# A change to a kernel

A Trainium2 kernel in Tile for eight cores. Each change is traced through the code before it is run; then its result is given, and at the end why.

## The inputs

From the reference program:

~~~python
kernel_name = 'mk_xattn_seq_d2_seqx_r4_2eff22'
~~~

The reference program's inputs, by name, type and shape, before any split over the cores:

~~~text
x: bfloat16 [64, 256, 256]
ctx_1024: bfloat16 [64, 77, 256]
L0_xattn_trans_W: bfloat16 [512, 256]
L0_xattn_trans_b: bfloat16 [256]
L1_xattn_Wq: bfloat16 [3, 256, 256]
L1_xattn_bq: bfloat16 [3, 256]
L1_xattn_Wk: bfloat16 [3, 256, 256]
L1_xattn_bk: bfloat16 [3, 256]
L1_xattn_Wv: bfloat16 [3, 256, 256]
L1_xattn_bv: bfloat16 [3, 256]
L1_xattn_gamma: bfloat16 [3, 256]
L1_xattn_beta: bfloat16 [3, 256]
L1_xattn_Wff: bfloat16 [3, 256, 256]
L1_xattn_bff: bfloat16 [3, 256]
~~~

## The kernel

This version passes the check below.

~~~python
from concourse import bass, mybir
from concourse.masks import make_identity
F32, BF16 = mybir.dt.float32, mybir.dt.bfloat16
AF, ALU, AX = mybir.ActivationFunctionType, mybir.AluOpType, mybir.AxisListType
B, S, T, D = 8, 256, 77, 256
H, DH, L = 4, 64, 3
G, GB = 4, 2
GT = GB * S
TP = 80
EO, SO = 264, 400
def input_shard_spec():
    c = (("core_a", "core_b", "hbm"), None, None)
    return {"x": c, "ctx_1024": c}
class Builder:
    def __init__(self, tc, ins, outs):
        self.tc, self.nc, self.ins, self.outs = tc, tc.nc, ins, outs
    def setup(self, cst):
        nc, ins = self.nc, self.ins
        self.ident = cst.tile([128, 128], BF16, name="ident")
        make_identity(nc, self.ident[:])
        self.W0 = cst.tile([128, 4, D], BF16, name="W0")
        self.rows = rows = cst.tile([32, 128], BF16, name="rows")
        self.w = {}
        for n in ("Wq", "Wk", "Wv", "Wff"):
            self.w[n] = cst.tile([128, L, 2, D], BF16, name="w" + n)
        self.vb = cst.tile([128, L, D], BF16, name="vb")
        self.onecol = cst.tile([128, 1], BF16, name="onecol")
        nc.vector.memset(self.onecol[:], 1.0)
        self.V = [cst.tile([128, 4, H, DH + 1], BF16, name=f"V{i}") for i in range(6)]
        for v in self.V:
            nc.gpsimd.memset(v[:, :, :, DH:], 1.0)
        self.onerow = cst.tile([128, 128], BF16, name="onerow")
        nc.vector.memset(self.vb[:], 0.0)
        nc.gpsimd.memset(self.onerow[:], 0.0)
        nc.gpsimd.memset(self.onerow[0:1, :], 1.0)
        self.cols = cst.tile([128, 32], F32, name="cols")
        self.xt, self.ct = [], []
        for g in range(G):
            self.xt.append(cst.tile([128, 4, D], BF16, name=f"xt{g}"))
            self.ct.append(cst.tile([T, GB, D], BF16, name=f"ct{g}"))
        def load_x(g):
            nc.sync.dma_start(out=self.ct[g][:], in_=ins["ctx_1024"][GB * g:GB * g + GB].rearrange("b t d -> t b d"))
            nc.sync.dma_start(out=self.xt[g][:], in_=ins["x"][GB * g:GB * g + GB].rearrange("b (j p) d -> p (b j) d", p=128))
        nc.scalar.dma_start(out=self.xt[0][:, 0:2], in_=ins["x"][0:1].rearrange("b (j p) d -> p (b j) d", p=128))
        nc.sync.dma_start(out=self.ct[0][:], in_=ins["ctx_1024"][0:GB].rearrange("b t d -> t b d"))
        nc.sync.dma_start(out=self.xt[0][:, 2:4], in_=ins["x"][1:2].rearrange("b (j p) d -> p (b j) d", p=128))
        nc.sync.dma_start(out=self.W0[:], in_=ins["L0_xattn_trans_W"].rearrange("(k p) n -> p k n", p=128))
        nc.gpsimd.dma_start(out=rows[0:2, :], in_=ins["L0_xattn_trans_b"].rearrange("(m p) -> m p", p=128))
        for i, n in enumerate(("bq", "bk", "gamma", "beta", "bff")):
            nc.gpsimd.dma_start(out=rows[2 + 6 * i:8 + 6 * i, :], in_=ins["L1_xattn_" + n].rearrange("l (m p) -> (l m) p", p=128))
        nc.gpsimd.dma_start(out=self.vb[0:1], in_=ins["L1_xattn_bv"].rearrange("(o l) d -> o l d", o=1))
        for l in range(L):
            for n in ("Wq", "Wk", "Wv", "Wff"):
                nc.sync.dma_start(out=self.w[n][:, l], in_=ins["L1_xattn_" + n][l].rearrange("(k p) n -> p k n", p=128))
            if l < G - 1:
                load_x(l + 1)
    def setup_cols(self):
        nc, rows = self.nc, self.rows
        ps = self.psm.tile([128, 32], BF16, tag="mm", name="psr")
        nc.tensor.transpose(ps[:], rows[:], self.ident[0:32, 0:32])
        nc.vector.tensor_copy(self.cols[:], ps[:])
    def col(self, n, l, m):
        base = {"b0": 0, "bq": 2, "bk": 8, "gamma": 14, "beta": 20, "bff": 26}[n] + 2 * l + m
        return self.cols[:, base:base + 1]
    def mm(self, shape, dt=F32):
        return self.psm.tile(shape, dt, tag="mm", name="ps")
    def stage0(self, g):
        nc, wk = self.nc, self.wk
        xt, ct = self.xt[g], self.ct[g]
        ps = self.mm([128, 2, GT], BF16)
        for j in range(4):
            for k in range(2):
                nc.tensor.transpose(ps[:, k, j * 128:(j + 1) * 128], xt[:, j, k * 128:(k + 1) * 128], self.ident[:])
        xT = wk.tile([128, 2, GT], BF16, name="xT")
        nc.vector.tensor_copy(xT[:], ps[:])
        yield
        ps = self.mm([128, 2, GB, TP], BF16)
        for b in range(GB):
            for k in range(2):
                nc.tensor.transpose(ps[:, k, b, 0:T], ct[:, b, k * 128:(k + 1) * 128], self.ident[0:T, 0:T])
        cT = self.we.tile([128, 2, GB, TP], BF16, name="cT")
        nc.vector.tensor_copy(cT[:, :, :, 0:T], ps[:, :, :, 0:T])
        yield
        pss = self.mm([128, 5, T])
        for j in range(4):
            for k in range(2):
                nc.tensor.matmul(pss[:, j], lhsT=xT[:, k, j * 128:(j + 1) * 128], rhs=cT[:, k, j // 2, 0:T], start=k == 0, stop=k == 1)
        for b in range(GB):
            for k in range(2):
                nc.tensor.matmul(pss[0:T, 4, b:b + 1], lhsT=cT[:, k, b, 0:T], rhs=self.onecol[:], start=k == 0, stop=k == 1)
        nc.vector.tensor_copy(self.csums[:, GB * g:GB * g + GB], pss[0:T, 4, 0:GB])
        nmx = wk.tile([128, 4], F32, name="nmx")
        nc.vector.tensor_reduce(nmx[:], pss[:, 0:4], axis=AX.X, op=ALU.max, negate=True)
        p0 = wk.tile([128, 4, T], BF16, name="p0")
        sm = wk.tile([128, 4], F32, name="sm")
        for j in range(4):
            nc.scalar.activation(p0[:, j], pss[:, j], AF.Exp, bias=nmx[:, j:j + 1], accum_out=sm[:, j:j + 1])
        yield
        psw = self.mm([T, GB, D])
        for b in range(GB):
            for k in range(2):
                nc.tensor.matmul(psw[:, b], lhsT=cT[:, k, b, 0:T], rhs=self.W0[:, 2 + k], start=k == 0, stop=k == 1)
        cw = wk.tile([T, GB, D], BF16, name="cw")
        nc.vector.tensor_copy(cw[:], psw[:])
        yield
        rs = wk.tile([128, 4], F32, name="rs0")
        nc.vector.reciprocal(rs[:], sm[:])
        p0n = wk.tile([128, 4, T], BF16, name="p0n")
        nc.vector.tensor_tensor(p0n[:], p0[:], rs[:].unsqueeze(2).to_broadcast([128, 4, T]), op=ALU.mult)
        ps = self.mm([T, 4, 128], BF16)
        for j in range(4):
            nc.tensor.transpose(ps[:, j], p0n[:, j], self.ident[:])
        pT = wk.tile([T, 4 * 128], BF16, name="pT")
        nc.scalar.copy(pT[:], ps[:].rearrange("p a b -> p (a b)"))
        yield
        if g == 0:
            self.setup_cols()
        E = self.we.tile([128, 2, GT], BF16, name="E")
        for m in range(2):
            ph = self.mm([128, GT])
            for k in range(2):
                nc.tensor.matmul(ph[:], lhsT=self.W0[:, k, m * 128:(m + 1) * 128], rhs=xT[:, k], start=k == 0, stop=False)
            for b in range(GB):
                nc.tensor.matmul(ph[:, b * S:(b + 1) * S], lhsT=cw[:, b, m * 128:(m + 1) * 128], rhs=pT[:, b * S:(b + 1) * S],
                                 start=False, stop=b == GB - 1)
            th = wk.tile([128, GT], BF16, name="th")
            nc.scalar.activation(th[:], ph[:], AF.Tanh, bias=self.col("b0", 0, m))
            nc.gpsimd.tensor_tensor(E[:, m], th[:], xT[:, m], op=ALU.add)
            yield
        self.E[g], self.cT[g] = E, cT
    def layer(self, g, l):
        nc, wk = self.nc, self.wk
        E, cT = self.E[g], self.cT[g]
        cross = l == 0
        nkt = 1 if cross else 2
        kw = T if cross else 128
        nt = GB * nkt
        tok = lambda k, t: (cT[:, k, t, 0:T] if cross else E[:, k, t * 128:(t + 1) * 128])
        QT = wk.tile([128, 2, GT], BF16, name="QT")
        KT = wk.tile([128, 2, GT], BF16, name="KT")
        kn = GB * T if cross else GT
        for m in range(2):
            ps = self.mm([128, GT])
            for k in range(2):
                nc.tensor.matmul(ps[:], lhsT=self.w["Wq"][:, l, k, m * 128:(m + 1) * 128], rhs=E[:, k], start=k == 0, stop=k == 1)
            nc.scalar.activation(QT[:, m], ps[:], AF.Relu, bias=self.col("bq", l, m))
            yield
            ps = self.mm([128, GT])
            for k in range(2):
                nc.tensor.matmul(ps[:, 0:kn], lhsT=self.w["Wk"][:, l, k, m * 128:(m + 1) * 128],
                                 rhs=cT[:, k, :, 0:T] if cross else E[:, k], start=k == 0, stop=k == 1)
            nc.vector.tensor_scalar(KT[:, m, 0:kn], ps[:, 0:kn], self.col("bk", l, m), 0.0, op0=ALU.add, op1=ALU.max)
            yield
        V = self.V[(g * L + l) % len(self.V)]
        for t in range(0, nt, 2):
            ps = self.mm([128, 2, D])
            for i in range(2):
                for k in range(2):
                    nc.tensor.matmul(ps[0:kw, i], lhsT=tok(k, t + i), rhs=self.w["Wv"][:, l, k], start=k == 0, stop=False)
                nc.tensor.matmul(ps[0:kw, i], lhsT=self.onerow[:, 0:kw], rhs=self.vb[:, l], start=False, stop=True)
            nc.scalar.activation(V[0:kw, t:t + 2, :, 0:DH], ps[0:kw].rearrange("p t (h d) -> p t h d", h=H), AF.Relu)
            yield
        P = []
        for b in range(GB):
            for kt in range(nkt):
                ko = b * T if cross else b * S + kt * 128
                pt = self.wp.tile([128, 2, 2, S], BF16, name="pt")
                pS = [self.pss.tile([128, 2, S], F32, name="pS") for _ in range(2)]
                for h in range(H):
                    hb, hs = h % 2, h // 2
                    nc.tensor.matmul(pS[hb][0:kw, hs], lhsT=KT[hb * 64:hb * 64 + 64, hs, ko:ko + kw],
                                     rhs=QT[hb * 64:hb * 64 + 64, hs, b * S:(b + 1) * S], start=True, stop=True)
                for hb in range(2):
                    nc.scalar.activation(pt[0:kw, hb], pS[hb][0:kw], AF.Exp, scale=0.125)
                P.append(pt)
                yield
        st = wk.tile([128, 4, 6], F32, name="st")
        mv = wk.tile([128, 4, 2], F32, name="mv")
        t2 = wk.tile([128, 4, D], BF16, name="t2")
        for b in range(GB):
            i0 = (g * L + l) * 4 + 2 * b
            r = self.rs[:, i0:i0 + 2, :]
            pO = self.pso.tile([128, 2, 512], F32, name="pO")
            pE = pO[:, :, EO:EO + D // 2].bitcast(BF16)
            for i in range(2):
                t = 2 * b + i
                for k in range(2):
                    nc.tensor.transpose(pE[:, i, k * 128:(k + 1) * 128], E[:, k, t * 128:(t + 1) * 128], self.ident[:])
                for k in range(2):
                    nc.tensor.matmul(pO[:, i, SO:SO + 1], lhsT=E[:, k, t * 128:(t + 1) * 128], rhs=self.onecol[:], start=k == 0, stop=k == 1)
                for h in range(H):
                    for kt in range(nkt):
                        nc.tensor.matmul(pO[:, i, h * (DH + 1):(h + 1) * (DH + 1)], lhsT=P[b * nkt + kt][0:kw, h % 2, h // 2, i * 128:(i + 1) * 128],
                                         rhs=V[0:kw, b * nkt + kt, h], start=kt == 0, stop=kt == nkt - 1)
            o4 = pO[:, :, 0:H * (DH + 1)].rearrange("p i (h e) -> p i h e", h=H)
            nc.vector.reciprocal(r, o4[:, :, :, DH])
            t1 = wk.tile([128, 2, H, DH], F32, name="t1")
            nc.vector.tensor_tensor(t1[:], o4[:, :, :, 0:DH], r.unsqueeze(3).to_broadcast([128, 2, H, DH]), op=ALU.mult)
            nc.vector.tensor_tensor(t2[:, 2 * b:2 * b + 2], t1[:].rearrange("p i h d -> p i (h d)"), pE, op=ALU.add)
            nc.vector.tensor_copy(self.sums[:, i0:i0 + 2], pO[:, :, SO])
            for t in (2 * b, 2 * b + 1):
                nc.vector.bn_stats(st[:, t], t2[:, t])
                nc.vector.bn_aggr(mv[:, t], st[:, t])
            yield
        sd = wk.tile([128, 4], F32, name="sd")
        nc.vector.tensor_scalar(sd[:], mv[:, :, 1], D / (D - 1.0), None, op0=ALU.mult)
        nc.gpsimd.tensor_tensor(sd[:], sd[:], self.half[:], op=ALU.pow)
        rstd = wk.tile([128, 4], F32, name="rstd")
        nc.vector.tensor_scalar(rstd[:], sd[:], 1e-8, None, op0=ALU.add)
        nc.vector.reciprocal(rstd[:], rstd[:])
        nmr = wk.tile([128, 4], F32, name="nmr")
        nc.vector.scalar_tensor_tensor(nmr[:], mv[:, :, 0], -1.0, rstd[:], op0=ALU.mult, op1=ALU.mult)
        xh = wk.tile([128, 4, D], BF16, name="xh")
        for t in range(4):
            nc.gpsimd.tensor_scalar(xh[:, t], t2[:, t], rstd[:, t:t + 1], nmr[:, t:t + 1], op0=ALU.mult, op1=ALU.add)
        yield
        yield
        psX = self.mm([128, 2, GT], BF16)
        for t in range(4):
            for k in range(2):
                nc.tensor.transpose(psX[:, k, t * 128:(t + 1) * 128], xh[:, t, k * 128:(k + 1) * 128], self.ident[:])
        E1 = wk.tile([128, 2, GT], BF16, name="E1")
        for k in range(2):
            nc.vector.tensor_scalar(E1[:, k], psX[:, k], self.col("gamma", l, k), self.col("beta", l, k), op0=ALU.mult, op1=ALU.add)
        yield
        E2 = self.we.tile([128, 2, GT], BF16, name="E")
        for m in range(2):
            ps = self.mm([128, GT])
            for k in range(2):
                nc.tensor.matmul(ps[:], lhsT=self.w["Wff"][:, l, k, m * 128:(m + 1) * 128], rhs=E1[:, k], start=k == 0, stop=k == 1)
            y = wk.tile([128, GT], BF16, name="y")
            nc.scalar.activation(y[:], ps[:], AF.Identity, bias=self.col("bff", l, m))
            y2 = wk.tile([128, GT], BF16, name="y2")
            nc.vector.tensor_scalar(y2[:], y[:], 0.2, None, op0=ALU.mult)
            nc.vector.tensor_tensor(y2[:], y2[:], y[:], op=ALU.max)
            nc.gpsimd.tensor_tensor(E2[:, m], y2[:], E1[:, m], op=ALU.add)
            yield
        self.E[g] = E2
    def group(self, g):
        yield from self.stage0(g)
        for l in range(L):
            yield from self.layer(g, l)
        self.finish_group(g, self.E[g])
    def run(self, off):
        todo = sorted((k + off * g, g) for g in range(G) for k in range(200))
        its = [self.group(g) for g in range(G)]
        for _, g in todo:
            if its[g] is not None and next(its[g], "end") == "end":
                its[g] = None
    def finish_group(self, g, E):
        nc, wk, tc = self.nc, self.wk, self.tc
        psE = self.mm([128, 4, D], BF16)
        for t in range(4):
            for k in range(2):
                nc.tensor.transpose(psE[:, t, k * 128:(k + 1) * 128], E[:, k, t * 128:(t + 1) * 128], self.ident[:])
        mine, every = self.mine[g], self.every[g]
        nc.scalar.copy(mine[:], psE[:].rearrange("p t d -> p (t d)"))
        with tc.collective(replica_groups=[list(range(8))], shared_outs=[every[:]], sems=1) as cc:
            (recv,) = cc.sems
            n = cc.remote_dma_broadcast_einops(every[:], mine[:], remote_sem=recv, repeat="R p f -> S p R f")
            cc.wait_inc(recv, n, acquire=[every[:]])
        dst = self.outs[0].rearrange("(r g b) (j p) d -> g p r (b j) d", r=8, g=G, p=128)[g]
        for r in range(8):
            nc.sync.dma_start(out=dst[:, r], in_=every[:, r].rearrange("p (t d) -> p t d", t=4))
def kernel(tc, ins, outs):
    nc = tc.nc
    bl = Builder(tc, ins, outs)
    with (
        tc.sbuf_pool(name="cst", bufs=1) as cst,
        tc.sbuf_pool(name="wk", bufs=3) as wk,
        tc.sbuf_pool(name="wp", bufs=8) as wp,
        tc.sbuf_pool(name="we", bufs=6) as we,
        tc.psum_pool(name="psm", bufs=3) as psm,
        tc.psum_pool(name="pss", bufs=3) as pss,
        tc.psum_pool(name="pso", bufs=1) as pso,
    ):
        bl.wk, bl.wp, bl.we, bl.psm, bl.pss, bl.pso = wk, wp, we, psm, pss, pso
        bl.mine = [cst.tile([128, 4 * D], BF16, name=f"mine{g}") for g in range(G)]
        bl.every = [cst.tile([128, 8, 4 * D], BF16, name=f"every{g}") for g in range(G)]
        bl.rs = cst.tile([128, G * L * 4, H], F32, name="rsall")
        bl.sums = cst.tile([128, G * L * 4], F32, name="sums")
        bl.csums = cst.tile([T, B], F32, name="csums")
        bl.half = cst.tile([128, 4], F32, name="half")
        nc.gpsimd.memset(bl.half[:], 0.5)
        bl.setup(cst)
        bl.E, bl.cT = [None] * G, [None] * G
        bl.run(6)
~~~

## The check

Each version is built for the chip and then run in the instruction-level simulator with its race detector on. The run must end, and the outputs must be finite and agree with the reference within bounds. A version can fail by a data race, a semaphore race, a deadlock, NaN or inf, wrong values, a read of memory that it has not written, or a refusal by the build. The simulator fills memory that was never written with NaN and refuses most reads of bytes that still belong to an earlier tile. Tile gives a tile its slot at its first write; tiles of one tag take their slots in the order in which the code first writes them, while other ready work may be reordered; a deadlock over slots is found when the kernel is built.

## Change 1, to the kernel above

~~~diff
--- before.py
+++ after.py
@@ -7,6 +7,7 @@
 G, GB = 4, 2
 GT = GB * S
 TP = 80
+NEG = -4294967295.0
 EO, SO = 264, 400
 def input_shard_spec():
     c = (("core_a", "core_b", "hbm"), None, None)
@@ -26,7 +27,7 @@
         self.vb = cst.tile([128, L, D], BF16, name="vb")
         self.onecol = cst.tile([128, 1], BF16, name="onecol")
         nc.vector.memset(self.onecol[:], 1.0)
-        self.V = [cst.tile([128, 4, H, DH + 1], BF16, name=f"V{i}") for i in range(6)]
+        self.V = [cst.tile([128, 4, H, DH + 1], BF16, name=f"V{i}") for i in range(G)]
         for v in self.V:
             nc.gpsimd.memset(v[:, :, :, DH:], 1.0)
         self.onerow = cst.tile([128, 128], BF16, name="onerow")
@@ -128,7 +129,41 @@
             nc.gpsimd.tensor_tensor(E[:, m], th[:], xT[:, m], op=ALU.add)
             yield
         self.E[g], self.cT[g] = E, cT
-    def layer(self, g, l):
+    def safe_probs(self, b, QT, KT, kw, nkt, keys):
+        nc, sf = self.nc, self.sf
+        nk = kw * nkt
+        ko = b * nk
+        pm = self.mm([128, S])
+        for k in range(2):
+            nc.tensor.matmul(pm[:, 0:nk], lhsT=self.ones[:], rhs=keys(k), start=k == 0, stop=k == 1)
+        km = sf.tile([128, S], F32, name="km")
+        nc.vector.tensor_scalar(km[:, 0:nk], pm[:, 0:nk], 0.0, None, op0=ALU.not_equal)
+        kn = sf.tile([128, S], F32, name="kn")
+        nc.vector.tensor_scalar(kn[:, 0:nk], pm[:, 0:nk], 0.0, 8.0 * NEG, op0=ALU.is_equal, op1=ALU.mult)
+        pts = [self.wp.tile([128, 2, 2, S], BF16, name="pt") for _ in range(nkt)]
+        for i in range(2):
+            for hb in range(2):
+                ps = self.mm([128, 2, S])
+                for hs in range(2):
+                    q0 = b * S + i * 128
+                    nc.tensor.matmul(ps[:, hs, 0:nk], lhsT=QT[hb * 64:hb * 64 + 64, hs, q0:q0 + 128],
+                                     rhs=KT[hb * 64:hb * 64 + 64, hs, ko:ko + nk], start=True, stop=True)
+                sc = sf.tile([128, 2, S], F32, name="sc")
+                bc = lambda a: a[:, 0:nk].unsqueeze(1).to_broadcast([128, 2, nk])
+                nc.vector.tensor_tensor(sc[:, :, 0:nk], ps[:, :, 0:nk], bc(km), op=ALU.mult)
+                nc.vector.tensor_tensor(sc[:, :, 0:nk], sc[:, :, 0:nk], bc(kn), op=ALU.add)
+                mx = sf.tile([128, 2], F32, name="mx")
+                nc.vector.tensor_reduce(mx[:], sc[:, :, 0:nk], axis=AX.X, op=ALU.max)
+                pq = sf.tile([128, 2, S], BF16, name="pq")
+                nc.vector.tensor_tensor(sc[:, :, 0:nk], sc[:, :, 0:nk], mx[:].unsqueeze(2).to_broadcast([128, 2, nk]), op=ALU.subtract)
+                nc.scalar.activation(pq[:, :, 0:nk], sc[:, :, 0:nk], AF.Exp, scale=0.125)
+                for kt in range(nkt):
+                    pp = self.mm([128, 2, 128], BF16)
+                    for hs in range(2):
+                        nc.tensor.transpose(pp[0:kw, hs], pq[:, hs, kt * kw:(kt + 1) * kw], self.ident[:])
+                    nc.vector.tensor_copy(pts[kt][0:kw, hb, :, i * 128:(i + 1) * 128], pp[0:kw])
+        return pts
+    def layer(self, g, l, safe):
         nc, wk = self.nc, self.wk
         E, cT = self.E[g], self.cT[g]
         cross = l == 0
@@ -151,7 +186,7 @@
                                  rhs=cT[:, k, :, 0:T] if cross else E[:, k], start=k == 0, stop=k == 1)
             nc.vector.tensor_scalar(KT[:, m, 0:kn], ps[:, 0:kn], self.col("bk", l, m), 0.0, op0=ALU.add, op1=ALU.max)
             yield
-        V = self.V[(g * L + l) % len(self.V)]
+        V = self.V[g]
         for t in range(0, nt, 2):
             ps = self.mm([128, 2, D])
             for i in range(2):
@@ -161,7 +196,9 @@
             nc.scalar.activation(V[0:kw, t:t + 2, :, 0:DH], ps[0:kw].rearrange("p t (h d) -> p t h d", h=H), AF.Relu)
             yield
         P = []
-        for b in range(GB):
+        for b in range(GB if safe else 0):
+            P += self.safe_probs(b, QT, KT, kw, nkt, lambda k: cT[:, k, b, 0:T] if cross else E[:, k, b * S:(b + 1) * S])
+        for b in range(0 if safe else GB):
             for kt in range(nkt):
                 ko = b * T if cross else b * S + kt * 128
                 pt = self.wp.tile([128, 2, 2, S], BF16, name="pt")
@@ -194,6 +231,10 @@
                                          rhs=V[0:kw, b * nkt + kt, h], start=kt == 0, stop=kt == nkt - 1)
             o4 = pO[:, :, 0:H * (DH + 1)].rearrange("p i (h e) -> p i h e", h=H)
             nc.vector.reciprocal(r, o4[:, :, :, DH])
+            if safe:
+                mq = wk.tile([128, 2], F32, name="mq")
+                nc.vector.tensor_scalar(mq[:], pO[:, :, SO], 0.0, None, op0=ALU.not_equal)
+                nc.vector.tensor_tensor(r, r, mq[:].unsqueeze(2).to_broadcast([128, 2, H]), op=ALU.mult)
             t1 = wk.tile([128, 2, H, DH], F32, name="t1")
             nc.vector.tensor_tensor(t1[:], o4[:, :, :, 0:DH], r.unsqueeze(3).to_broadcast([128, 2, H, DH]), op=ALU.mult)
             nc.vector.tensor_tensor(t2[:, 2 * b:2 * b + 2], t1[:].rearrange("p i h d -> p i (h d)"), pE, op=ALU.add)
@@ -236,32 +277,55 @@
             nc.gpsimd.tensor_tensor(E2[:, m], y2[:], E1[:, m], op=ALU.add)
             yield
         self.E[g] = E2
-    def group(self, g):
+    def group(self, g, safe=False):
         yield from self.stage0(g)
         for l in range(L):
-            yield from self.layer(g, l)
-        self.finish_group(g, self.E[g])
+            yield from self.layer(g, l, safe)
+        self.finish_group(g, self.E[g], safe)
+    def flag(self):
+        nc, wk = self.nc, self.wk
+        ck = wk.tile([128, 3], F32, name="ck")
+        rs = self.rs[:].rearrange("p a h -> p (a h)")
+        nc.vector.tensor_reduce(ck[:, 0:1], rs, axis=AX.X, op=ALU.min)
+        nc.vector.tensor_reduce(ck[:, 1:2], rs, axis=AX.X, op=ALU.max)
+        nc.vector.tensor_reduce(ck[:, 2:3], self.sums[:], axis=AX.X, op=ALU.min, apply_absolute_value=True)
+        nc.vector.tensor_scalar(ck[:, 0:1], ck[:, 0:1], 1e-30, None, op0=ALU.is_gt)
+        nc.vector.tensor_scalar(ck[:, 1:2], ck[:, 1:2], 1e30, None, op0=ALU.is_lt)
+        nc.vector.tensor_scalar(ck[:, 2:3], ck[:, 2:3], 0.0, None, op0=ALU.is_gt)
+        nc.vector.tensor_reduce(ck[:, 0:1], ck[:], axis=AX.X, op=ALU.min)
+        nc.vector.tensor_scalar(self.mine[G - 1][:, 4 * D:4 * D + 1], ck[:, 0:1], -1.0, 1.0, op0=ALU.mult, op1=ALU.add)
+    def any_flag(self):
+        nc, wk = self.nc, self.wk
+        fl = wk.tile([128, 1], BF16, name="fl")
+        nc.vector.tensor_reduce(fl[:], self.every[G - 1][:, :, 4 * D], axis=AX.X, op=ALU.max)
+        ps = self.mm([1, 1])
+        nc.tensor.matmul(ps[:], lhsT=fl[:], rhs=self.onecol[:], start=True, stop=True)
+        cnt = wk.tile([1, 1], mybir.dt.int32, name="cnt")
+        nc.vector.tensor_copy(cnt[:], ps[:])
+        return nc.values_load(cnt[0:1, 0:1], min_val=0, max_val=128)
     def run(self, off):
         todo = sorted((k + off * g, g) for g in range(G) for k in range(200))
         its = [self.group(g) for g in range(G)]
         for _, g in todo:
             if its[g] is not None and next(its[g], "end") == "end":
                 its[g] = None
-    def finish_group(self, g, E):
+    def finish_group(self, g, E, safe):
         nc, wk, tc = self.nc, self.wk, self.tc
         psE = self.mm([128, 4, D], BF16)
         for t in range(4):
             for k in range(2):
                 nc.tensor.transpose(psE[:, t, k * 128:(k + 1) * 128], E[:, k, t * 128:(t + 1) * 128], self.ident[:])
         mine, every = self.mine[g], self.every[g]
-        nc.scalar.copy(mine[:], psE[:].rearrange("p t d -> p (t d)"))
+        if g == G - 1 and not safe:
+            self.flag()
+        nc.scalar.copy(mine[:, 0:4 * D], psE[:].rearrange("p t d -> p (t d)"))
         with tc.collective(replica_groups=[list(range(8))], shared_outs=[every[:]], sems=1) as cc:
             (recv,) = cc.sems
             n = cc.remote_dma_broadcast_einops(every[:], mine[:], remote_sem=recv, repeat="R p f -> S p R f")
             cc.wait_inc(recv, n, acquire=[every[:]])
         dst = self.outs[0].rearrange("(r g b) (j p) d -> g p r (b j) d", r=8, g=G, p=128)[g]
         for r in range(8):
-            nc.sync.dma_start(out=dst[:, r], in_=every[:, r].rearrange("p (t d) -> p t d", t=4))
+            nc.sync.dma_start(out=dst[:, r], in_=every[:, r, 0:4 * D].rearrange("p (t d) -> p t d", t=4))
 def kernel(tc, ins, outs):
     nc = tc.nc
     bl = Builder(tc, ins, outs)
@@ -275,13 +339,24 @@
         tc.psum_pool(name="pso", bufs=1) as pso,
     ):
         bl.wk, bl.wp, bl.we, bl.psm, bl.pss, bl.pso = wk, wp, we, psm, pss, pso
-        bl.mine = [cst.tile([128, 4 * D], BF16, name=f"mine{g}") for g in range(G)]
-        bl.every = [cst.tile([128, 8, 4 * D], BF16, name=f"every{g}") for g in range(G)]
+        fw = [4 * D + (2 if g == G - 1 else 0) for g in range(G)]
+        bl.mine = [cst.tile([128, fw[g]], BF16, name=f"mine{g}") for g in range(G)]
+        bl.every = [cst.tile([128, 8, fw[g]], BF16, name=f"every{g}") for g in range(G)]
         bl.rs = cst.tile([128, G * L * 4, H], F32, name="rsall")
-        bl.sums = cst.tile([128, G * L * 4], F32, name="sums")
-        bl.csums = cst.tile([T, B], F32, name="csums")
+        bl.sums = cst.tile([128, G * L * 4 + B], F32, name="sums")
+        nc.vector.memset(bl.sums[:, G * L * 4:], 1.0)
+        bl.csums = bl.sums[0:T, G * L * 4:]
+        nc.vector.memset(bl.mine[G - 1][:, 4 * D:], 0.0)
+        bl.ones = cst.tile([128, 128], BF16, name="ones")
+        nc.gpsimd.memset(bl.ones[:], 1.0)
         bl.half = cst.tile([128, 4], F32, name="half")
         nc.gpsimd.memset(bl.half[:], 0.5)
         bl.setup(cst)
         bl.E, bl.cT = [None] * G, [None] * G
         bl.run(6)
+        with tc.If(bl.any_flag() > 0):
+            with tc.sbuf_pool(name="sf", bufs=1) as sf:
+                bl.sf = sf
+                for g in range(G):
+                    for _ in bl.group(g, safe=True):
+                        pass
~~~

### Trace

1. Hunks in order.
- `NEG` is a Python constant.
- `V` goes from 6 tiles to `G` = 4, indexed `V[g]`.
- New `safe_probs` uses PSUM tag "mm", `pt` of `wp`, and a new pool `sf` with tags km, kn, sc, mx, pq. `layer` takes `safe`.
- The probability loop splits on `safe`. `mq` joins `wk`.
- `flag` and `any_flag` add `ck`, `fl`, `cnt` to `wk`, read `rs`, `sums` and `every[3]`, and write column 1024 of `mine[3]`.
- `finish_group` calls `flag`, copies into `mine[:, 0:4 * D]`, and stores `every[:, r, 0:4 * D]`.
- `mine[3]` and `every[3]` widen to 1026 elements. `csums` becomes a view of `sums`, now 56 wide. `ones` is new.
- A `tc.If` holds a second pass over the groups, with `sf` open inside the other pools.

2. `V = self.V[g]`: does layer 1 overwrite values that layer 0 still reads? Group 0 uses V0 three times. The ACT write of layer 1 is a write after the layer 0 matmul reads of the same tile, which Tile tracks. Layer 1 needs E from layer 0 anyway, and the ones column at DH is never overwritten. Layer 0 writes partitions 0:77 and tiles 0..1; layer 1 writes 0:128 and tiles 0..3, then reads just those. Nothing is stale.

3. Is everything that `flag` reads written? `rs` is [128,48,4], with `i0 = (g * L + l) * 4 + 2 * b`. First trip 0..1; g=1, l=1, b=0 gives 16..17; last, g=3, l=2, b=1, gives 46..47. `sums[:, 0:48]` is covered likewise. Columns 48:56 are memset to 1.0 on all partitions before `csums` writes 0:77, so partitions 77..127 hold 1.0. Group 3 starts 18 ticks after group 0 with an equal number of yields, so its finish is traced last. All earlier writes precede the read in code.

4. Column 1024 of `mine[3]`: the memset writes 1024:1026, then `flag` writes 1024, and ACT writes 0:1024. All 1026 elements are written before the broadcast. `every[3]` is [128,8,1026], which matches "S p R f". The reduce in `any_flag` comes after the acquire of `every[:]`. The flags reach all eight cores, so all cores count the same value and branch alike.

5. `any_flag`: `fl` [128,1] bf16 as lhsT and `onecol` [128,1] give a [1,1] result in PSUM; VectorE copies it to int32 in SBUF. The maximum count is 128, equal to `max_val`. A max reduction to bf16 sums nothing. For ordinary data `rs` is a reciprocal of a sum of exponentials that are at least 1, and a token sum of exactly 0 is unlikely. The branch is then probably skipped, but it is still built.

6. Operands in `safe_probs`: `pm[:, 0:nk]` is at most 256 fp32. `ps` [128,2,256] fp32 is 2048 bytes, one bank. Its two start groups are each a single complete matmul on disjoint columns, so the second clearing bits loses no partial sum. Each `tensor_tensor` has at most one PSUM input, within the Trainium skill's PSUM page rule of one PSUM tensor input for VectorE. `pp` is bf16, and the [128,kw] slice transposes to [kw,128], also for kw = 77. No GpSimd instruction touches PSUM. Legal as printed.

7. Slots in the branch: `psm` has 3 slots. `pm` ends after kn, `ps` after the first multiply, `pp` after its copy. `pt` needs 2 to 4 tiles of 8. With one `sf` buffer, km of b=1 waits for the last use of km of b=0, which never waits on b=1. The next sc waits on the activation, and the next pq on transposes already issued in code order. No cycle follows. PSUM banks remain 3 + 3 + 2 = 8.

8. SBUF space: does the new pool fit? Sizes per partition, each tile rounded to 32 bytes.
- `cst`: ident 256, W0 2048, rows 256, w 12288, vb 1536, onecol 32: 16416. V 4 × 2080 = 8320: 24736. onerow 256, cols 128: 25120. xt 8192, ct 4096: 37408. mine 3 × 2048 + 2080: 45632. every 3 × 16384 + 16416: 111200. rs 768, sums 224, ones 256, half 32: 112480.
- `wk`, one set: xT 2048, nmx 32, p0 640, sm 32, cw 1024, rs0 32, p0n 640, pT 1024, th 1024 make 6496. QT and KT 4096, st 96, mv 32, t2 2048, t1 2048, sd, rstd and nmr 96, xh 2048, E1 2048, y 1024, y2 1024 make 21056. mq, ck, fl and cnt add 128: 21184. Three sets: 63552.
- `wp`: 8 × 2048 = 16384. `we`: 6 × (640 + 2048) = 16128.
- These sum to 208544.
- `sf`: km 1024, kn 1024, sc 2 × 256 × 4 = 2048, mx 32, pq 1024: 5152.
- Total 213696.

9. The limit: the Trainium skill's SBUF page gives 224 KiB active less 16 KiB of descriptor scratch, about 208 KiB, or 212992 bytes. The new total exceeds it by 704 bytes. As a check, the earlier version has V at 12480, mine 8192, every 65536, sums 192, csums 32 and no ones: `cst` 116320. With `wk` 3 × 21056 = 63168, `wp` 16384 and `we` 16128 it totals 212000, which fits by 992 bytes. The same count therefore agrees with the passing code.

10. Can another pool's bytes serve `sf`? `with tc.sbuf_pool(name="sf", bufs=1)` is nested in the `with` that holds cst, wk, wp and we, and the branch uses all of them. Nothing has been given back. If the once-allocated tags ck, fl and cnt took one slot each, 192 bytes would be saved, still 512 over. Only with small tiles not rounded at all does the total fall: about 738 in `wk`, 74 in `cst` and 24 in `mx`, giving 212860, which would fit by 132 bytes. The finding leans on the rounding.

11. Remaining places: DMA stores `every[:, r, 0:4 * D]` as 1024 contiguous elements, the right width. The second write of `outs` lies in the branch, after the first in code. `mq` [128,2] broadcasts to [128,2,4], matching `r`. Whether a collective inside `tc.If` is accepted is not shown by the printed lines.

12. Weighing: values, PSUM banks, slots and order close. The riskiest new data access, `every[G - 1][:, :, 4 * D]`, closes on `acquire=[every[:]]`. What remains is the `sf` pool, which takes the padded SBUF total to 213696 against 212992. A build refusal for lack of space comes before any run and is the likeliest first failure, with doubt left by the 704-byte margin and the rounding of small tiles.

Verdict before the run: the build refuses it (chance of passing: 42 in 100).

### Result

The version was refused by the build.

~~~text
ValueError: Not enough space for pool "sf" with 5.03125 kb per partition, max_allocated=0 in MemoryType.SB. There was 4.1875 kb per partition left
Pool allocated at kernel.py:383
~~~

## Trying a fix

Steps 8 and 9 found this: `sf` wants 5.03125 kb, their 5152 bytes. Only 4.1875 kb, or 4288 bytes, remain, so it is 864 short, not 704. Placing `sc` in the slots of `t1` in `wk`, also 2048 bytes, frees enough without touching the passes' buffering.

~~~diff
--- before.py
+++ after.py
@@ -149,5 +149,5 @@
                     nc.tensor.matmul(ps[:, hs, 0:nk], lhsT=QT[hb * 64:hb * 64 + 64, hs, q0:q0 + 128],
                                      rhs=KT[hb * 64:hb * 64 + 64, hs, ko:ko + nk], start=True, stop=True)
-                sc = sf.tile([128, 2, S], F32, name="sc")
+                sc = self.wk.tile([128, 2, S], F32, name="t1")
                 bc = lambda a: a[:, 0:nk].unsqueeze(1).to_broadcast([128, 2, nk])
                 nc.vector.tensor_tensor(sc[:, :, 0:nk], ps[:, :, 0:nk], bc(km), op=ALU.mult)
~~~

Pool `sf` falls to 1024 + 1024 + 32 + 1024 = 3104 bytes, under 4288, and `wk` does not grow: `t1` is already 2048 bytes, and `E` shares slots by name in the same way. Each `sc` ends with its activation, before the `t1` tiles of the layer are written, so three slots make no cycle. The remaining risk is a fault that the refusal hid, chiefly the collectives inside `tc.If` or the load of the flag. Chance of passing: 75 in 100.

The patched version passed the check.

The run confirms that the pools now fit, that the collectives in `tc.If` and the flag load build, and that the version passes the check; it does not show that the branch was taken, and the patched version was not run on a chip. The patch cures the shortage and keeps all of the change. It gives up only the separate space of `sc`, whose writes now wait for uses of `t1` slots. No printed place needs the same mend.

## Why change 1 failed

The rule, which the message shows, is that a pool must fit in what the open pools leave. `sf` is nested inside the `with` that still holds `cst`, `wk`, `wp` and `we`, so nothing is given back first. Before the change no such pool was opened. Cutting `V` to `G` tiles freed 4160 bytes, which the wider and new tiles and the branch needed and more.

On a chip. The build refuses this version, so no program exists and nothing reaches a chip.

The trace in hindsight. The verdict was right, and step 8 decided it: its 5152 bytes for `sf` equal the message exactly. Step 9 has a false margin: "exceeds it by 704 bytes". The message gives 5152 - 4288 = 864. The sum in step 8 recounts to 208544, so 212832 bytes were available by that count, 160 fewer than 212992, or 160 bytes are held that the printed tiles do not show. Likewise "fits by 992 bytes" becomes 832 if the same 160 apply. On the same condition, step 10's "still 512 over" becomes 672 over, and its "would fit by 132 bytes" becomes 28 bytes too many. Step 12 repeats the 704.

Step 10's doubt is settled for `sf`: 5152 includes `mx` padded from 8 to 32, so small tiles are rounded. Step 11 left open a collective inside `tc.If`; the patched version keeps it and passed. No second fault showed.

To carry over. When a change opens a new SBUF pool inside pools that stay open, add up every tag times its buffers, padded to 32 bytes, and compare with the space left; allow for bytes that the printed tiles do not explain, 160 by the count here.
